# A change to a kernel

A Trainium2 kernel in Tile. Each change is traced through the code before it is run; then its result is given, and at the end why.

## The inputs

From the reference program:

~~~python
kernel_name = 'mk_adaln_d2_jaxref_r4_6d61d8'
~~~

The reference program's inputs, by name, type and shape:

~~~text
L0_attn_query: float32 [4, 2048, 256]
L0_attn_Wq: float32 [256, 256]
L0_attn_bq: float32 [256]
L0_attn_Wk: float32 [256, 256]
L0_attn_bk: float32 [256]
L0_attn_Wv: float32 [256, 256]
L0_attn_bv: float32 [256]
L0_attn_Wo: float32 [256, 256]
L0_attn_bo: float32 [256]
L0_attn_proj: float32 [16, 64, 16]
L0_ffn_Wr: float32 [48, 256]
L0_ffn_W1: float32 [48, 4, 256, 256]
L0_ffn_b1: float32 [48, 4, 256]
L0_ffn_W2: float32 [48, 4, 256, 64]
L0_ffn_b2: float32 [48, 4, 64]
L0_c: float32 [4, 256]
L0_wmod: float32 [256, 1536]
L1_attn_A_log: float32 [16, 256]
L1_attn_B: float32 [16, 256]
L1_attn_C: float32 [256, 16]
L1_attn_D: float32 [256]
L1_ffn_W_r: float32 [256, 256]
L1_ffn_W_k: float32 [256, 256]
L1_ffn_W_v: float32 [256, 256]
L1_ffn_mu_r: float32 [256]
L1_ffn_mu_k: float32 [256]
L1_c: float32 [4, 256]
L1_wmod: float32 [256, 1536]
~~~

## The kernel

This version passes the check below.

~~~python
from contextlib import ExitStack
import concourse.bass as bass
import concourse.tile as tile
from concourse import mybir
from concourse.masks import make_identity
from concourse._compat import with_exitstack
F32 = mybir.dt.float32
I32 = mybir.dt.int32
BF16 = mybir.dt.bfloat16
AF = mybir.ActivationFunctionType
ALU = mybir.AluOpType
AX = mybir.AxisListType
PSUM = bass.MemoryType.PSUM
DRAM = bass.MemoryType.DRAM
P = 128
B, N, D = 4, 2048, 256
H, DH, J = 16, 16, 64
NE, CAP, NS, M, KO = 48, 256, 4, 256, 64
T = B * N
NB = 4
NT = 4
KC = D // P
NST = 16
NCH = N // P
CG = 32
EPS_LN = 1e-5
EPS_FEAT = 1e-4
EPS_DEN = 0.01
RATIO = J ** -0.5
C_SEL, C_SLOT, C_EROW, C_IOTA, C_PAIR, C_SHIFT, C_LAG, C_SIGN, C_BACK, C_CARRY, C_TURN, C_END = \
    0, 8, 10, 58, 186, 314, 442, 571, 700, 702, 766, 894
class Net:
    def __init__(self, ctx, tc, a, out):
        self.ctx, self.tc, self.nc, self.a, self.out = ctx, tc, tc.nc, a, out
    def setup(self):
        nc, tc, a = self.nc, self.tc, self.a
        cp = self.cp = self.ctx.enter_context(tc.tile_pool(name="const", bufs=1))
        self.dram = self.ctx.enter_context(tc.tile_pool(name="dram", bufs=1, space=DRAM))
        self.stat = self.ctx.enter_context(tc.tile_pool(name="stat", bufs=2))
        self.x = cp.tile([P, T // P, D], F32, name="x")
        self.xs = []
        xv = a["x"].rearrange("(g t p) c -> g p t c", p=P, t=NT)
        for g in range(B * NB):
            xt = self.x[:, g * NT:(g + 1) * NT, :]
            nc.sync.dma_start(out=xt, in_=xv[g])
            self.xs.append(xt)
        self.cst = cp.tile([P, C_END], F32, name="cst")
        nc.scalar.dma_start(out=self.cst, in_=a["cst"])
        self.ident = cp.tile([P, P], F32, name="ident")
        make_identity(nc, self.ident)
        self.ones = cp.tile([P, P], F32, name="ones")
        nc.vector.memset(self.ones, 1.0)
        self.lneps = cp.tile([P, 1], F32, name="lneps")
        nc.vector.memset(self.lneps, EPS_LN)
        self.modT, self.sc = [], []
        with tc.tile_pool(name="modw", bufs=1) as mw, tc.tile_pool(name="modp", bufs=2, space=PSUM) as mp:
            for l in range(2):
                cT = mw.tile([P, KC, B], F32, name=f"cT{l}")
                nc.scalar.dma_start(out=cT, in_=a[f"c{l}"])
                sg = mw.tile([P, KC, B], F32, name=f"sg{l}")
                nc.scalar.activation(sg, cT, AF.Sigmoid)
                sc = cp.tile([P, KC, B], F32, name=f"sc{l}")
                nc.vector.tensor_mul(sc, cT, sg)
                wm = mw.tile([P, KC, 6 * D], F32, name=f"wm{l}")
                nc.scalar.dma_start(out=wm, in_=a[f"wmod{l}"])
                ps = mp.tile([P, 12, B], F32, name="ps_mod")
                for j in range(12):
                    for kc in range(KC):
                        nc.tensor.matmul(ps[:, j, :], wm[:, kc, j * P:(j + 1) * P], sc[:, kc, :],
                                         start=kc == 0, stop=kc == KC - 1)
                mt = cp.tile([P, 12, B], F32, name=f"modT{l}")
                nc.vector.tensor_copy(mt, ps)
                for j in (2, 8):
                    nc.vector.tensor_scalar(mt[:, j:j + 2, :], ps[:, j:j + 2, :], 1.0, None, ALU.add)
                self.clip(mw, mt[:, 4:6, :], ps[:, 4:6, :], [P, 2, B])
                self.modT.append(mt)
                self.sc.append(sc)
    def clip(self, pool, out, g, shape):
        nc = self.nc
        sign = pool.tile(shape, F32, name="clip_s")
        nc.vector.tensor_scalar(sign, g, 0.0, 2.0, ALU.is_ge, ALU.mult)
        mag = pool.tile(shape, F32, name="clip_m")
        nc.vector.tensor_copy(mag, g)
        nc.vector.scalar_tensor_tensor(mag, mag, -1.0, mag, ALU.mult, ALU.max)
        nc.vector.tensor_scalar(mag, mag, 0.25, None, ALU.max)
        nc.vector.scalar_tensor_tensor(out, sign, 1.0, mag, ALU.subtract, ALU.mult)
    def rows(self, pool, psum, l, idx, kind, name):
        nc = self.nc
        bc = pool.tile([P, B, D], F32, name=name, bufs=1)
        with self.tc.tile_pool(name=f"rows_{name}", bufs=1) as tmp:
            w = tmp.tile([P, KC, D], F32, name="wrow")
            nc.scalar.dma_start(out=w, in_=self.a[f"wmod{l}"][:, :, idx * D:(idx + 1) * D])
            sc = tmp.tile([P, KC, B, P], F32, name="scrow")
            nc.vector.tensor_copy(sc, self.sc[l].unsqueeze(3).to_broadcast([P, KC, B, P]))
            for b in range(B):
                ps = psum.tile([P, 512], F32, name="mm")
                for kc in range(KC):
                    nc.tensor.matmul(ps[:, 0:D], sc[:, kc, b, :], w[:, kc, :],
                                     start=kc == 0, stop=kc == KC - 1)
                if kind == "plus1":
                    nc.vector.tensor_scalar(bc[:, b, :], ps[:, 0:D], 1.0, None, ALU.add)
                elif kind == "clip":
                    self.clip(tmp, bc[:, b, :], ps[:, 0:D], [P, D])
                else:
                    nc.vector.tensor_copy(bc[:, b, :], ps[:, 0:D])
        return bc
    def norm_stats(self, b):
        nc = self.nc
        mv = self.stat.tile([P, NB * NT, 2], F32, name="mv")
        for g in range(NB):
            for i in range(NT):
                st = self.stat.tile([P, 6], F32, name="bnst", bufs=4)
                nc.vector.bn_stats(st, self.xs[b * NB + g][:, i, :])
                nc.vector.bn_aggr(mv[:, g * NT + i, :], st)
        sd = self.stat.tile([P, NB * NT], F32, name="sd")
        nc.scalar.activation(sd, mv[:, :, 1], AF.Sqrt, bias=self.lneps)
        rs = self.stat.tile([P, NB * NT], F32, name="rs")
        nc.vector.reciprocal(rs, sd)
        return mv, rs
    def norm_T(self, pool, psum, b, l, first, dst):
        nc = self.nc
        mv, rs = self.norm_stats(b)
        mt = self.modT[l]
        for g in range(NB):
            hT = dst(g)
            xh = pool.tile([P, NT, D], F32, name="xh", bufs=2)
            for i in range(NT):
                t = g * NT + i
                nc.vector.tensor_scalar(xh[:, i, :], self.xs[b * NB + g][:, i, :], mv[:, t, 0:1], rs[:, t:t + 1],
                                        ALU.subtract, ALU.mult)
            for kc in range(KC):
                ps = psum.tile([P, 512], F32, name="mm")
                for i in range(NT):
                    nc.tensor.transpose(ps[:, i * P:(i + 1) * P], xh[:, i, kc * P:(kc + 1) * P], self.ident)
                nc.scalar.activation(hT[:, kc, :], ps, AF.Identity,
                                     bias=mt[:, first + kc, b:b + 1], scale=mt[:, first + 2 + kc, b:b + 1])
            yield g
    def attention(self):
        nc, tc, a, ident, ones = self.nc, self.tc, self.a, self.ident, self.ones
        sel = self.cst[:, C_SEL:C_SEL + 8]
        with ExitStack() as own:
            def pool(name, bufs, **k):
                return own.enter_context(tc.tile_pool(name=name, bufs=bufs, **k))
            aw = pool("aw", 1)
            pmm = pool("pmm", 2, space=PSUM)
            ga = self.rows(aw, pmm, 0, 2, "clip", "ga")
            ab, a2, a3 = pool("ab", 1), pool("a2", 2), pool("a3", 3)
            pbig, pacc = pool("pbig", 2, space=PSUM), pool("pacc", 1, space=PSUM)
            W = {}
            for n in ("Wq", "Wk", "Wv", "Wo"):
                W[n] = aw.tile([P, KC, D], F32, name=n)
                nc.scalar.dma_start(out=W[n], in_=a[n])
            bqk = aw.tile([P, 2, KC], F32, name="bqk")
            nc.scalar.dma_start(out=bqk[:, 0, :], in_=a["bq"])
            nc.scalar.dma_start(out=bqk[:, 1, :], in_=a["bk"])
            bvo = aw.tile([P, 2, D], F32, name="bvo")
            nc.scalar.dma_start(out=bvo[:, 0, :], in_=a["bv"].partition_broadcast(P))
            nc.scalar.dma_start(out=bvo[:, 1, :], in_=a["bo"].partition_broadcast(P))
            pj = aw.tile([P, KC, 512], F32, name="pj")
            nc.scalar.dma_start(out=pj, in_=a["proj"])
            nc.vector.tensor_scalar(pj, pj, float(DH) ** -0.25, None, ALU.mult)
            epsc = aw.tile([P, P], F32, name="epsc")
            nc.vector.memset(epsc, EPS_FEAT)
            def project(hT, w, which, dst):
                sq = a2.tile([P, KC, 512], F32, name="sq")
                for mo in range(KC):
                    ps = pmm.tile([P, 512], F32, name="mm")
                    for kc in range(KC):
                        nc.tensor.matmul(ps, W[w][:, kc, mo * P:(mo + 1) * P], hT[:, kc, :],
                                         start=kc == 0, stop=kc == KC - 1)
                    bias = bqk[:, which, mo:mo + 1]
                    nc.scalar.activation(sq[:, mo, :], ps, AF.Square, bias=bias)
                    nc.vector.tensor_scalar(dst[:, mo, :], ps, bias, None, ALU.add)
                return sq
            def norms(sq, dst):
                ps = pmm.tile([P, 512], F32, name="mm")
                for i in range(NT):
                    for kc in range(KC):
                        c0 = i * H + kc * 8
                        nc.tensor.matmul(ps[:, c0:c0 + 8], sq[:, kc, i * P:(i + 1) * P], sel, start=True, stop=True)
                nc.vector.tensor_copy(dst, ps[:, 0:NT * H].rearrange("p (t h) -> p t h", h=H))
            def features(xT, i, bias):
                ps = pbig.tile([P, H, J], F32, name="big")
                for kc in range(KC):
                    nc.tensor.matmul(ps[:, kc * 8:(kc + 1) * 8, :], xT[:, kc, i * P:(i + 1) * P], pj[:, kc, :],
                                     start=True, stop=True)
                if callable(bias):
                    bias = bias(ps)
                e = a3.tile([P, H, J], F32, name="e")
                nc.vector.tensor_tensor(e, ps, bias.unsqueeze(2).to_broadcast([P, H, J]), ALU.subtract)
                nc.scalar.activation(e, e, AF.Exp)
                return e
            for b in range(B):
                hTs = []
                def block(g):
                    hTs.append(a2.tile([P, KC, 512], F32, name="hT"))
                    return hTs[-1]
                steps = self.norm_T(a2, pmm, b, 0, 0, block)
                qT = ab.tile([P, KC, N], F32, name="qT")
                qd = a2.tile([P, NB * NT, H], F32, name="qd")
                kT = ab.tile([P, KC, N], F32, name="kT")
                kd = a2.tile([P, NB * NT, H], F32, name="kd")
                va = ab.tile([P, NB * NT, 8, 33], F32, name="va")
                nc.gpsimd.memset(va[:, :, :, 32:33], 1.0)
                mk = a2.tile([P, 8, NB], F32, name="mk")
                for blk in range(NB):
                    next(steps)
                    hT = hTs[blk]
                    kblk = kT[:, :, blk * 512:(blk + 1) * 512]
                    norms(project(hT, "Wk", 1, kblk), kd[:, blk * NT:(blk + 1) * NT, :])
                    norms(project(hT, "Wq", 0, qT[:, :, blk * 512:(blk + 1) * 512]), qd[:, blk * NT:(blk + 1) * NT, :])
                    for i in range(NT):
                        ps = pmm.tile([P, 512], F32, name="mm")
                        t = blk * NT + i
                        for kc in range(KC):
                            nc.tensor.matmul(ps[:, 0:D], hT[:, kc, i * P:(i + 1) * P], W["Wv"][:, kc, :],
                                             start=kc == 0, stop=kc == KC - 1)
                        nc.vector.tensor_tensor(va[:, t, :, 0:32], ps[:, 0:D].rearrange("p (c d) -> p c d", d=32),
                                                bvo[:, 0, :].rearrange("p (c d) -> p c d", d=32), ALU.add)
                    for c in range(0, 8, 2):
                        ps = pbig.tile([P, 2, 512], F32, name="big")
                        for u in range(2):
                            cc = (c + u) % 4
                            nc.tensor.matmul(ps[:, u, :], pj[:, c // 4, cc * P:(cc + 1) * P], kblk[:, c // 4, :],
                                             start=True, stop=True)
                        nc.vector.tensor_reduce(mk[:, c:c + 2, blk], ps, AX.X, ALU.max)
                mk8 = a2.tile([P, 8], F32, name="mk8")
                nc.vector.tensor_reduce(mk8, mk, AX.X, ALU.max)
                ps = pmm.tile([P, 512], F32, name="mm")
                nc.tensor.transpose(ps[0:8, 0:P], mk8, ident)
                st = a2.tile([8, 2], F32, name="st")
                nc.vector.tensor_reduce(st, ps[0:8, 0:P].rearrange("p (i j) -> p i j", j=J), AX.X, ALU.max)
                se = a2.tile([8, 8, 2], F32, name="se")
                nc.vector.tensor_tensor(se, ident[0:8, 0:8].unsqueeze(2).to_broadcast([8, 8, 2]),
                                        st.unsqueeze(1).to_broadcast([8, 8, 2]), ALU.mult)
                ps = pmm.tile([P, 512], F32, name="mm")
                nc.tensor.matmul(ps[:, 0:H], ones[0:8, :], se.rearrange("p c i -> p (c i)"), start=True, stop=True)
                kb = a2.tile([P, NB * NT, H], F32, name="kb")
                nc.vector.tensor_tensor(kb, kd, ps[:, 0:H].unsqueeze(1).to_broadcast([P, NB * NT, H]), ALU.add)
                kvp = pacc.tile([P, 8, 33], F32, name="kvp")
                vsp = pacc.tile([P, 8, 33], F32, name="vsp")
                last = NB * NT - 1
                for t in range(NB * NT):
                    e = features(kT, t, kb[:, t, :]).rearrange("p h j -> p (h j)")
                    for c in range(8):
                        nc.tensor.matmul(kvp[:, c, :], e[:, c * P:(c + 1) * P], va[:, t, c, :],
                                         start=t == 0 and c == 0, stop=t == last and c == 7, skip_group_check=True)
                    nc.tensor.matmul(vsp, epsc, va[:, t, :, :], start=t == 0, stop=t == last)
                vs = a2.tile([P, 8, 33], F32, name="vs")
                nc.scalar.copy(vs, vsp)
                kv = a2.tile([P, 8, 34], F32, name="kv")
                nc.gpsimd.memset(kv, 0.0)
                for i in range(2):
                    r = slice(i * 64, (i + 1) * 64)
                    nc.vector.scalar_tensor_tensor(kv[r, :, i * 16:(i + 1) * 16], kvp[r, :, i * 16:(i + 1) * 16], RATIO,
                                                   vs[r, :, i * 16:(i + 1) * 16], ALU.mult, ALU.add)
                    nc.vector.scalar_tensor_tensor(kv[r, :, 32 + i:33 + i], kvp[r, :, 32:33], RATIO,
                                                   vs[r, :, 32:33], ALU.mult, ALU.add)
                ps = pmm.tile([P, 512], F32, name="mm")
                nc.tensor.matmul(ps[:, 0:272], epsc, kv.rearrange("p c d -> p (c d)"), start=True, stop=True)
                cv = a2.tile([P, 8, 34], F32, name="cv")
                nc.scalar.copy(cv, ps[:, 0:272].rearrange("p (c d) -> p c d", d=34))
                for blk in range(NB):
                    xt = self.xs[b * NB + blk]
                    for i in range(NT):
                        t = blk * NT + i
                        def bias(ps):
                            qm = a2.tile([P, H], F32, name="qm")
                            nc.vector.tensor_reduce(qm, ps, AX.X, ALU.max)
                            qb = a2.tile([P, H], F32, name="qb")
                            nc.vector.tensor_add(qb, qm, qd[:, t, :])
                            return qb
                        e = features(qT, t, bias).rearrange("p h j -> p (h j)")
                        pt = pbig.tile([P, 8, P], F32, name="big")
                        for c in range(8):
                            nc.tensor.transpose(pt[:, c, :], e[:, c * P:(c + 1) * P], ident)
                        eT = a2.tile([P, 8, P], F32, name="eT")
                        nc.scalar.copy(eT, pt)
                        ps = pmm.tile([P, 512], F32, name="mm")
                        for c in range(8):
                            nc.tensor.matmul(ps[:, c * 34:(c + 1) * 34], eT[:, c, :], kv[:, c, :], start=True, stop=True)
                        nd = a2.tile([P, 8, 34], F32, name="nd")
                        nc.vector.scalar_tensor_tensor(nd, ps[:, 0:272].rearrange("p (c d) -> p c d", d=34), RATIO,
                                                       cv, ALU.mult, ALU.add)
                        rd = a2.tile([P, 8, 2], F32, name="rd")
                        nc.vector.tensor_scalar(rd, nd[:, :, 32:34], EPS_DEN, None, ALU.max)
                        nc.vector.reciprocal(rd, rd)
                        o = a2.tile([P, 8, 2, DH], F32, name="o")
                        nc.vector.tensor_tensor(o, nd[:, :, 0:32].rearrange("p c (i d) -> p c i d", d=DH),
                                                rd.unsqueeze(3).to_broadcast([P, 8, 2, DH]), ALU.mult)
                        of = o.rearrange("p c i d -> p (c i d)")
                        ps = pmm.tile([P, 512], F32, name="mm")
                        for kc in range(KC):
                            nc.tensor.transpose(ps[:, kc * P:(kc + 1) * P], of[:, kc * P:(kc + 1) * P], ident)
                        oT = a2.tile([P, D], F32, name="oT")
                        nc.scalar.copy(oT, ps[:, 0:D])
                        ps = pmm.tile([P, 512], F32, name="mm")
                        for kc in range(KC):
                            nc.tensor.matmul(ps[:, 0:D], oT[:, kc * P:(kc + 1) * P], W["Wo"][:, kc, :],
                                             start=kc == 0, stop=kc == KC - 1)
                        y = a2.tile([P, D], F32, name="y")
                        nc.vector.tensor_tensor(y, ps[:, 0:D], bvo[:, 1, :], ALU.add)
                        nc.gpsimd.tensor_mul(y, y, ga[:, b, :])
                        nc.gpsimd.tensor_add(xt[:, i, :], xt[:, i, :], y)
    def experts(self):
        nc, tc, a, ident, ones = self.nc, self.tc, self.a, self.ident, self.ones
        cst = self.cst
        slot = cst[:, C_SLOT:C_SLOT + 2]
        iota = cst[:, C_IOTA:C_IOTA + P]
        HN = T // 2
        NBK = T // P
        hd = self.dram.tile([T, D], F32, name="hd")
        acc = self.dram.tile([T, D], F32, name="acc")
        tab = self.dram.tile([NE * NBK, 2 * P], F32, name="tab")
        cend = self.dram.tile([NE, NBK], F32, name="cend")
        with tc.tile_pool(name="ew", bufs=2) as ew, tc.tile_pool(name="ep", bufs=1) as ep:
            blk = ep.tile([P, 2, NE], F32, name="blk")
            ridx = ep.tile([P, 2, NE], I32, name="ridx")
            def weights(e):
                w1 = ew.tile([P, NS, KC, M], F32, name="w1")
                nc.sync.dma_start(out=w1, in_=a["W1"][e])
                w2 = ew.tile([P, NS, KC, KO], F32, name="w2")
                nc.sync.dma_start(out=w2, in_=a["W2"][e])
                b2 = ew.tile([1, D], F32, name="b2")
                nc.sync.dma_start(out=b2, in_=a["b2"][e:e + 1, :])
                return w1, w2, b2
            with tc.tile_pool(name="tk", bufs=1) as tk, tc.tile_pool(name="t2", bufs=2) as t2, \
                    tc.tile_pool(name="tp", bufs=3, space=PSUM) as tp:
                lg = tk.tile([P, HN], F32, name="lg")
                with tc.tile_pool(name="lnw", bufs=1) as lw:
                    cb = self.rows(lw, tp, 0, 4, "plus1", "cb")
                    sb = self.rows(lw, tp, 0, 3, "plain", "sb")
                    wr = lw.tile([P, KC, 64], F32, name="wr")
                    nc.scalar.dma_start(out=wr, in_=a["Wr"])
                    zero = lw.tile([P, NT, D], F32, name="zero")
                    nc.gpsimd.memset(zero, 0.0)
                    hv = hd.rearrange("(g t p) c -> g p t c", p=P, t=NT)
                    av = acc.rearrange("(g t p) c -> g p t c", p=P, t=NT)
                    for b in range(B):
                        mv, rs = self.norm_stats(b)
                        for g in range(NB):
                            n = b * NB + g
                            h = lw.tile([P, NT, D], F32, name="h", bufs=2)
                            for i in range(NT):
                                t = g * NT + i
                                nc.vector.scalar_tensor_tensor(h[:, i, :], self.xs[n][:, i, :], mv[:, t, 0:1],
                                                               cb[:, b, :], ALU.subtract, ALU.mult)
                                nc.vector.scalar_tensor_tensor(h[:, i, :], h[:, i, :], rs[:, t:t + 1],
                                                               sb[:, b, :], ALU.mult, ALU.add)
                            nc.sync.dma_start(out=hv[n], in_=h)
                            nc.scalar.dma_start(out=av[n], in_=zero)
                            hT = lw.tile([P, KC, 512], F32, name="hTe", bufs=2)
                            for kc in range(KC):
                                ps = tp.tile([P, 512], F32, name="mm")
                                for i in range(NT):
                                    nc.tensor.transpose(ps[:, i * P:(i + 1) * P], h[:, i, kc * P:(kc + 1) * P], ident)
                                nc.scalar.copy(hT[:, kc, :], ps)
                            r = slice(64 * (n // 8), 64 * (n // 8) + 64)
                            ps = tp.tile([P, 512], F32, name="mm")
                            for kc in range(KC):
                                nc.tensor.matmul(ps[r, :], wr[:, kc, :], hT[:, kc, :], start=kc == 0, stop=kc == KC - 1)
                            nc.scalar.activation(lg[r, (n % 8) * 512:(n % 8 + 1) * 512], ps[r, :], AF.Identity)
                with tc.tile_pool(name="tb", bufs=5) as tb:
                    def big(dt=F32):
                        return tb.tile([P, HN], dt, name="bigrow", tag="bigrow")
                    self.route(tk, t2, tp, big, lg, tab, cend)
                    cB = big()[:, 0:NE * NBK]
                    nc.sync.dma_start(out=cB, in_=cend.rearrange("e k -> (e k)").partition_broadcast(P))
                    for sh in range(2):
                        le = big()[:, 0:NE * NBK]
                        nc.vector.tensor_scalar(le, cB, slot[:, sh:sh + 1], None, ALU.is_le)
                        nc.vector.tensor_reduce(blk[:, sh, :], le.rearrange("p (e k) -> p e k", k=NBK), AX.X, ALU.add)
                        nc.vector.tensor_tensor(ridx[:, sh, :], blk[:, sh, :], cst[:, C_EROW:C_EROW + NE], ALU.add)
            with tc.tile_pool(name="e2", bufs=2) as e2, tc.tile_pool(name="e4", bufs=4) as e4, \
                    tc.tile_pool(name="gx", bufs=1) as gx, \
                    tc.tile_pool(name="pt", bufs=2, space=PSUM) as pt, \
                    tc.tile_pool(name="ph", bufs=3, space=PSUM) as ph, \
                    tc.tile_pool(name="py", bufs=2, space=PSUM) as py:
                b1 = gx.tile([P, NE, NS, KC], F32, name="b1")
                nc.scalar.dma_start(out=b1, in_=a["b1"])
                tok = gx.tile([P, 2, NE], I32, name="tok")
                wt = gx.tile([P, 2, NE], F32, name="wt")
                def find(e):
                    xg = []
                    for sh in range(2):
                        g = e4.tile([P, 2 * P], F32, name="g")
                        nc.gpsimd.indirect_dma_start(
                            out=g, out_offset=None, in_=tab[:, :],
                            in_offset=bass.IndirectOffsetOnAxis(ap=ridx[:, sh, e:e + 1], axis=0))
                        junk = e4.tile([P, P], F32, name="junk")
                        cnt = e4.tile([P, 1], F32, name="cnt")
                        nc.vector.tensor_scalar(junk, g[:, 0:P], slot[:, sh:sh + 1], None, ALU.is_le, ALU.add,
                                                accum_out=cnt)
                        nc.vector.scalar_tensor_tensor(tok[:, sh, e:e + 1], blk[:, sh, e:e + 1], float(P), cnt,
                                                       ALU.mult, ALU.add)
                        junk2 = e4.tile([P, P], F32, name="junk2")
                        nc.vector.scalar_tensor_tensor(junk2, iota, cnt, g[:, P:2 * P], ALU.is_equal, ALU.mult,
                                                       accum_out=wt[:, sh, e:e + 1])
                        x = e4.tile([P, D], F32, name="xg", bufs=6)
                        nc.gpsimd.indirect_dma_start(
                            out=x, out_offset=None, in_=hd[:, :],
                            in_offset=bass.IndirectOffsetOnAxis(ap=tok[:, sh, e:e + 1], axis=0))
                        xg.append(x)
                    return xg
                ahead = [find(0), find(1)]
                for e in range(NE):
                    if e == 4:
                        self.taps()
                    w1, w2, b2 = weights(e)
                    xg = ahead.pop(0)
                    if e + 2 < NE:
                        ahead.append(find(e + 2))
                    ps = pt.tile([P, KC, CAP], F32, name="xt")
                    for kc in range(KC):
                        for sh in range(2):
                            nc.tensor.transpose(ps[:, kc, sh * P:(sh + 1) * P], xg[sh][:, kc * P:(kc + 1) * P], ident)
                    xT = e2.tile([P, KC, CAP], F32, name="xT")
                    nc.vector.tensor_copy(xT, ps)
                    hg = e2.tile([P, NS, KC, CAP], F32, name="hg")
                    for s in range(NS):
                        ps = ph.tile([P, KC, CAP], F32, name="h")
                        for mo in range(KC):
                            for kc in range(KC):
                                nc.tensor.matmul(ps[:, mo, :], w1[:, s, kc, mo * P:(mo + 1) * P], xT[:, kc, :],
                                                 start=kc == 0, stop=kc == KC - 1)
                        for mo in range(KC):
                            nc.scalar.activation(hg[:, s, mo, :], ps[:, mo, :], AF.Gelu, bias=b1[:, e, s, mo:mo + 1])
                    ps = py.tile([P, 2, D], F32, name="y")
                    for sh in range(2):
                        for s in range(NS):
                            col = slice(s * KO, (s + 1) * KO)
                            nc.tensor.matmul(ps[:, sh, col], ones[0:1, :], b2[:, col], start=True, stop=False)
                            for mo in range(KC):
                                nc.tensor.matmul(ps[:, sh, col], hg[:, s, mo, sh * P:(sh + 1) * P], w2[:, s, mo, :],
                                                 start=False, stop=mo == KC - 1)
                    for sh in range(2):
                        ys = e4.tile([P, D], F32, name="ys")
                        nc.vector.tensor_scalar(ys, ps[:, sh, :], wt[:, sh, e:e + 1], None, ALU.mult)
                        nc.gpsimd.indirect_dma_start(
                            out=acc[:, :], out_offset=bass.IndirectOffsetOnAxis(ap=tok[:, sh, e:e + 1], axis=0),
                            in_=ys, in_offset=None, compute_op=ALU.add)
            with tc.tile_pool(name="er", bufs=3) as er, tc.tile_pool(name="epp", bufs=2, space=PSUM) as epp:
                gb = self.rows(er, epp, 0, 5, "clip", "gb")
                av = acc.rearrange("(g t p) c -> g p t c", p=P, t=NT)
                for n in range(B * NB):
                    r = er.tile([P, NT, D], F32, name="r")
                    nc.sync.dma_start(out=r, in_=av[n])
                    nc.vector.tensor_tensor(r, r, gb[:, n // NB, :].unsqueeze(1).to_broadcast([P, NT, D]), ALU.mult)
                    nc.gpsimd.tensor_add(self.xs[n], self.xs[n], r)
    def route(self, tk, t2, tp, big, lg, tab, cend):
        nc, ident, ones, cst = self.nc, self.ident, self.ones, self.cst
        pair = cst[:, C_PAIR:C_PAIR + P]
        shift = cst[:, C_SHIFT:C_SHIFT + P]
        NBK = T // P
        def cross(mat, col):
            ps = tp.tile([P, 512], F32, name="mm")
            nc.tensor.matmul(ps[:, 0:1], mat, col, start=True, stop=True)
            return ps[:, 0:1]
        def column(name):
            return t2.tile([P, 1], F32, name=name)
        mx = column("mx")
        nc.vector.tensor_reduce(mx, lg, AX.X, ALU.max)
        ps = tp.tile([P, 512], F32, name="mm")
        nc.tensor.transpose(ps[0:1, 0:P], mx, ident)
        mr = tk.tile([1, 2, P], F32, name="mr")
        nc.scalar.copy(mr[:, 0, :], ps[0:1, 0:P])
        for i in range(2):
            nc.vector.tensor_max(mr[:, 1, i * 64:(i + 1) * 64], mr[:, 0, 0:64], mr[:, 0, 64:P])
        ps = tp.tile([P, 512], F32, name="mm")
        nc.tensor.matmul(ps[:, 0:1], mr[:, 1, :], ones[0:1, 0:1], start=True, stop=True)
        nm = column("nm")
        nc.vector.tensor_scalar(nm, ps[:, 0:1], -1.0, None, ALU.mult)
        u = big()
        nc.scalar.activation(u, lg, AF.Exp, bias=nm)
        bits = lg.bitcast(I32)
        key = big(I32)
        nc.vector.tensor_scalar(key, bits, 31, -2147483648, ALU.arith_shift_right, ALU.bitwise_or)
        nc.vector.tensor_tensor(key, key, bits, ALU.bitwise_xor)
        half = big(I32)
        nc.vector.tensor_scalar(half, key, 16, None, ALU.logical_shift_right)
        hi = big()
        nc.vector.tensor_copy(hi, half)
        nc.vector.tensor_scalar(half, key, 65535, None, ALU.bitwise_and)
        lo = big()
        nc.vector.tensor_copy(lo, half)
        def largest(v, start):
            t = column("thr")
            nc.vector.memset(t, start)
            cand = column("cand")
            nc.vector.memset(cand, start + 32768.0)
            junk = tk.tile([P, T // 2], BF16, name="junkrow")
            for bit in range(15, -1, -1):
                cnt = column("cnt_r")
                nc.vector.tensor_scalar(junk, v, cand, None, ALU.is_ge, ALU.add, accum_out=cnt)
                tot = cross(pair, cnt)
                inc = column("inc")
                nc.vector.tensor_scalar(inc, tot, float(CAP), float(1 << bit), ALU.is_ge, ALU.mult)
                if bit:
                    cand = column("cand")
                    nc.vector.scalar_tensor_tensor(cand, inc, float(1 << (bit - 1)), t, ALU.add, ALU.add)
                tn = column("thr")
                nc.vector.tensor_add(tn, t, inc)
                t = tn
            return t
        t1 = largest(hi, 0.0)
        eq = big()
        nc.vector.tensor_scalar(eq, hi, t1, None, ALU.is_equal)
        v = big()
        nc.vector.scalar_tensor_tensor(v, lo, 1.0, eq, ALU.add, ALU.mult)
        nc.vector.tensor_scalar(eq, hi, t1, 70000.0, ALU.is_gt, ALU.mult)
        nc.vector.tensor_add(v, v, eq)
        t3 = largest(v, 1.0)
        ngt, neq, nsel, den = (column(n) for n in ("ngt", "neq", "nsel", "den"))
        gt = big()
        nc.vector.tensor_scalar(gt, v, t3, None, ALU.is_gt, ALU.add, accum_out=ngt)
        eq = big()
        nc.vector.tensor_scalar(eq, v, t3, None, ALU.is_equal, ALU.add, accum_out=neq)
        need = column("need")
        nc.vector.tensor_scalar(need, cross(pair, ngt), -1.0, float(CAP), ALU.mult, ALU.add)
        off = column("off")
        nc.vector.tensor_copy(off, cross(shift, neq))
        one = ones[:, 0:1].to_broadcast([P, T // 2])
        rank = big()
        nc.vector.tensor_tensor_scan(rank, one, eq, off, ALU.mult, ALU.add)
        nc.vector.scalar_tensor_tensor(eq, rank, need, eq, ALU.is_le, ALU.mult)
        sel = big()
        nc.vector.scalar_tensor_tensor(sel, gt, 1.0, eq, ALU.mult, ALU.add, accum_out=nsel)
        off = column("off")
        nc.vector.tensor_copy(off, cross(shift, nsel))
        cum = big()
        nc.vector.tensor_tensor_scan(cum, one, sel, off, ALU.mult, ALU.add)
        w = big()
        nc.vector.scalar_tensor_tensor(w, u, 1.0, sel, ALU.mult, ALU.mult, accum_out=den)
        rden = column("rden")
        nc.vector.reciprocal(rden, cross(pair, den))
        nc.vector.tensor_scalar(w, w, rden, None, ALU.mult)
        ce = tk.tile([P, NBK // 2], F32, name="ce")
        nc.vector.tensor_copy(ce, cum.rearrange("p (k i) -> p k i", i=P)[:, :, P - 1])
        tv = tab.rearrange("(e h k) c -> h e k c", e=NE, h=2)
        cv = cend.rearrange("e (h k) -> h e k", h=2)
        for h in range(2):
            r = slice(64 * h, 64 * h + NE)
            nc.sync.dma_start(out=cv[h], in_=ce[r, :])
            nc.sync.dma_start(out=tv[h][:, :, 0:P], in_=cum[r, :].rearrange("p (k i) -> p k i", i=P))
            nc.scalar.dma_start(out=tv[h][:, :, P:2 * P], in_=w[r, :].rearrange("p (k i) -> p k i", i=P))
    def taps(self):
        nc, tc, a = self.nc, self.tc, self.a
        self.kr = self.dram.tile([D, 2 * P], F32, name="kr")
        self.gk = self.dram.tile([D, NST, P], F32, name="gk")
        lag = self.cst[:, C_LAG:C_LAG + P + 1]
        sign = self.cst[:, C_SIGN:C_SIGN + P + 1]
        sh = [P, NST, P + 1]
        with tc.tile_pool(name="taps", bufs=1) as tp:
            ssm = tp.tile([P, 3, KC, NST], F32, name="ssm")
            for i, n in enumerate(("A_log", "Bs", "Cs")):
                nc.scalar.dma_start(out=ssm[:, i, :, :], in_=a[n])
            dd = tp.tile([P, KC], F32, name="dd")
            nc.scalar.dma_start(out=dd, in_=a["Dd"])
            cbw = tp.tile([P, KC, NST], F32, name="cbw")
            nc.vector.tensor_mul(cbw, ssm[:, 1, :, :], ssm[:, 2, :, :])
            for c in range(KC):
                e = tp.tile(sh, F32, name="etap")
                nc.vector.tensor_tensor(e, ssm[:, 0, c, :].unsqueeze(2).to_broadcast(sh),
                                        lag.unsqueeze(1).to_broadcast(sh), ALU.mult)
                nc.scalar.activation(e, e, AF.Exp)
                nc.vector.tensor_tensor(e, e, cbw[:, c, :].unsqueeze(2).to_broadcast(sh), ALU.mult)
                nc.vector.tensor_tensor(e, e, sign.unsqueeze(1).to_broadcast(sh), ALU.mult)
                k = tp.tile([P, 2 * P], F32, name="ktap")
                nc.gpsimd.memset(k, 0.0)
                nc.vector.tensor_reduce(k[:, P:2 * P], e[:, :, 0:P].rearrange("p s l -> p l s"), AX.X, ALU.add)
                nc.vector.tensor_tensor(k[:, P:P + 1], k[:, P:P + 1], dd[:, c:c + 1], ALU.add)
                nc.scalar.dma_start(out=self.kr[c * P:(c + 1) * P, :], in_=k)
                nc.scalar.dma_start(out=self.gk[c * P:(c + 1) * P, :, :], in_=e[:, :, 1:P + 1])
    def ssm(self):
        nc, tc, a, cst = self.nc, self.tc, self.a, self.cst
        carry = cst[:, C_CARRY:C_CARRY + T // P]
        with ExitStack() as own:
            def pool(name, bufs, **k):
                return own.enter_context(tc.tile_pool(name=name, bufs=bufs, **k))
            hp, gp = pool("sh", 1), pool("sg", 1)
            h = hp.tile([P, D, B, NCH + 1], F32, name="hch")
            nc.gpsimd.memset(h[:, :, :, 0:1], 0.0)
            pn = pool("pn", 1, space=PSUM)
            ga = self.rows(gp, pn, 1, 2, "clip", "ga1")
            with tc.tile_pool(name="sn", bufs=2) as sn:
                cb = self.rows(sn, pn, 1, 1, "plus1", "cb1")
                sb = self.rows(sn, pn, 1, 0, "plain", "sb1")
                for b in range(B):
                    mv, rs = self.norm_stats(b)
                    nb = self.stat.tile([P, NB * NT], F32, name="nb")
                    nc.vector.scalar_tensor_tensor(nb, mv[:, :, 0], -1.0, rs, ALU.mult, ALU.mult)
                    for g in range(NB):
                        xh = sn.tile([P, NT, D], F32, name="xh")
                        for i in range(NT):
                            t = g * NT + i
                            nc.scalar.activation(xh[:, i, :], self.xs[b * NB + g][:, i, :], AF.Identity,
                                                 bias=nb[:, t:t + 1], scale=rs[:, t:t + 1])
                        for i in range(0, NT, 2):
                            ps = pn.tile([P, 2, D], F32, name="turn")
                            nc.tensor.matmul(ps, cst[:, C_TURN:C_TURN + P], xh[:, i:i + 2, :], start=True, stop=True)
                            k = 1 + g * NT + i
                            hm = sn.tile([P, 2, D], F32, name="hm")
                            nc.vector.tensor_tensor(hm, ps, cb[:, b, :].unsqueeze(1).to_broadcast([P, 2, D]), ALU.mult)
                            nc.vector.tensor_tensor(h[:, :, b, k:k + 2].rearrange("p c t -> p t c"), hm,
                                                    sb[:, b, :].unsqueeze(1).to_broadcast([P, 2, D]), ALU.add)
            tt, s2 = pool("tt", 5), pool("s2", 2)
            py, pst = pool("py", 5, space=PSUM), pool("pst", 1, space=PSUM)
            dk = gp.tile([P, D // 4], F32, name="dk")
            nc.scalar.dma_start(out=dk, in_=a["A_quad"])
            nc.scalar.activation(dk, dk, AF.Exp, scale=float(P))
            NG = CG // 4
            for G in range(D // CG):
                c0 = G * CG
                taps = []
                for q in range(4):
                    t = tt.tile([P, 8, P], F32, name="tap")
                    src = bass.AP(tensor=self.kr.tensor, offset=self.kr.offset + (c0 + q * 8) * 2 * P + 1,
                                  ap=[[1, P], [2 * P, 8], [1, P]])
                    nc.sync.dma_start(out=t, in_=src)
                    taps.append(t)
                gt = s2.tile([P, NG, P], F32, name="gt")
                for j in range(4):
                    nc.sync.dma_start(out=gt[32 * j:32 * j + NST, :, :],
                                      in_=self.gk[c0 + j:c0 + CG:4, :, :].rearrange("g s l -> s g l"))
                rt = s2.tile([P, (CG + 1) * NST], F32, name="rt")
                nc.scalar.dma_start(
                    out=rt, in_=a["A_row"][c0 * NST:(c0 + CG + 1) * NST].partition_broadcast(P))
                nc.scalar.activation(rt, rt, AF.Exp, scale=cst[:, C_BACK:C_BACK + 1])
                nc.vector.tensor_scalar(rt, rt, cst[:, C_BACK + 1:C_BACK + 2], None, ALU.mult)
                ps = pst.tile([P, NG, B, NCH], F32, name="st")
                for g in range(NG):
                    for j in range(4):
                        c = 4 * g + j
                        nc.tensor.matmul(ps[32 * j:32 * (j + 1), g, :, :], rt[:, c * NST:c * NST + 32],
                                         h[:, c0 + c, :, 0:NCH], start=g == 0, stop=g == NG - 1, skip_group_check=True)
                d0 = s2.tile([P, NG, T // P], F32, name="d0")
                nc.vector.tensor_tensor(d0, dk[:, G * NG:(G + 1) * NG].unsqueeze(2).to_broadcast([P, NG, T // P]),
                                        carry.unsqueeze(1).to_broadcast([P, NG, T // P]), ALU.mult)
                st = s2.tile([P, NG, B, NCH], F32, name="stt")
                nc.vector.tensor_tensor_scan(st.rearrange("p g b k -> p (g b k)"), d0.rearrange("p g k -> p (g k)"),
                                             ps.rearrange("p g b k -> p (g b k)"), 0.0, ALU.mult, ALU.add)
                ys = [py.tile([P, NG, B, NCH], F32, name="y") for _ in range(4)]
                for j in range(4):
                    for g in range(NG):
                        c = 4 * g + j
                        nc.tensor.matmul(ys[j][:, g, :, :], taps[c // 8][:, c % 8, :], h[:, c0 + c, :, 1:NCH + 1],
                                         start=g == 0, stop=False, skip_group_check=True)
                for g in range(NG):
                    for j in range(4):
                        r = slice(32 * j, 32 * j + NST)
                        nc.tensor.matmul(ys[j][:, g, :, :], gt[r, g, :], st[r, g, :, :],
                                         start=False, stop=g == NG - 1, skip_group_check=True)
                for j in range(4):
                    yo = s2.tile([P, NG, B, NCH], F32, name="yo")
                    gac = ga[:, :, c0 + j:c0 + CG:4].rearrange("p b g -> p g b")
                    nc.vector.tensor_tensor(yo, ys[j], gac.unsqueeze(3).to_broadcast([P, NG, B, NCH]), ALU.mult)
                    xc = self.x[:, :, c0 + j:c0 + CG:4].rearrange("p k g -> p g k")
                    nc.vector.tensor_tensor(xc, xc, yo.rearrange("p g b k -> p g (b k)"), ALU.add)
    def mix(self):
        nc, tc, a = self.nc, self.tc, self.a
        with ExitStack() as own:
            def pool(name, bufs, **k):
                return own.enter_context(tc.tile_pool(name=name, bufs=bufs, **k))
            lw = pool("lw", 1)
            pm = pool("pm", 4, space=PSUM)
            gb = self.rows(lw, pm, 1, 5, "clip", "gb1")
            lh, l2 = pool("lh", 2), pool("l2", 2)
            W = {}
            for n in ("W_r", "W_k", "W_v"):
                W[n] = lw.tile([P, KC, D], F32, name=n)
                nc.scalar.dma_start(out=W[n], in_=a[n])
            mu = lw.tile([P, 2, KC], F32, name="mu")
            nc.scalar.dma_start(out=mu[:, 0, :], in_=a["mu_r"])
            nc.scalar.dma_start(out=mu[:, 1, :], in_=a["mu_k"])
            for b in range(B):
                hT = lh.tile([P, KC, N + 1], F32, name="hT1")
                nc.gpsimd.memset(hT[:, :, 0:1], 0.0)
                list(self.norm_T(l2, pm, b, 1, 6, lambda g: hT[:, :, 1 + g * 512:1 + (g + 1) * 512]))
                for blk in range(NB):
                    xt = self.xs[b * NB + blk]
                    prev = hT[:, :, blk * 512:(blk + 1) * 512]
                    dl = l2.tile([P, KC, 512], F32, name="dl")
                    nc.gpsimd.tensor_sub(dl, hT[:, :, blk * 512 + 1:(blk + 1) * 512 + 1], prev)
                    xrk = []
                    for w in range(2):
                        xm = l2.tile([P, KC, 512], F32, name=f"xm{w}")
                        for kc in range(KC):
                            nc.vector.scalar_tensor_tensor(xm[:, kc, :], dl[:, kc, :], mu[:, w, kc:kc + 1],
                                                           prev[:, kc, :], ALU.mult, ALU.add)
                        xrk.append(xm)
                    xr, xk = xrk
                    ka = l2.tile([P, KC, 512], F32, name="ka")
                    for mo in range(KC):
                        ps = pm.tile([P, 512], F32, name="mm")
                        for kc in range(KC):
                            nc.tensor.matmul(ps, W["W_k"][:, kc, mo * P:(mo + 1) * P], xk[:, kc, :],
                                             start=kc == 0, stop=kc == KC - 1)
                        nc.scalar.activation(ka[:, mo, :], ps, AF.Relu)
                        nc.gpsimd.tensor_mul(ka[:, mo, :], ka[:, mo, :], ka[:, mo, :])
                    ob = l2.tile([P, NT, D], F32, name="ob")
                    for i in range(NT):
                        ps = pm.tile([P, 512], F32, name="mm")
                        for j, (l, w) in enumerate(((xr, "W_r"), (ka, "W_v"))):
                            for kc in range(KC):
                                nc.tensor.matmul(ps[:, j * D:(j + 1) * D], l[:, kc, i * P:(i + 1) * P], W[w][:, kc, :],
                                                 start=kc == 0, stop=kc == KC - 1)
                        r = l2.tile([P, D], F32, name="r")
                        nc.scalar.activation(r, ps[:, 0:D], AF.Sigmoid)
                        nc.vector.tensor_tensor(ob[:, i, :], ps[:, D:2 * D], r, ALU.mult)
                        nc.gpsimd.tensor_mul(ob[:, i, :], ob[:, i, :], gb[:, b, :])
                        nc.gpsimd.tensor_add(ob[:, i, :], ob[:, i, :], xt[:, i, :])
                    n = b * NB + blk
                    nc.sync.dma_start(out=self.out.rearrange("(g t p) c -> g p t c", p=P, t=NT)[n], in_=ob)
@with_exitstack
def adaln_kernel(ctx: ExitStack, tc: tile.TileContext, a, out):
    net = Net(ctx, tc, a, out)
    net.setup()
    net.attention()
    net.experts()
    net.ssm()
    net.mix()
def _arrays(i):
    import numpy as np
    def f(n):
        return np.asarray(i[n])
    def halves(w, n=P):
        return np.ascontiguousarray(np.moveaxis(w.reshape(KC, n, -1), 1, 0)).reshape((n, KC) + w.shape[1:])
    out = {"x": f("L0_attn_query").reshape(T, D)}
    for n, src in (("Wq", "L0_attn_Wq"), ("Wk", "L0_attn_Wk"), ("Wv", "L0_attn_Wv"), ("Wo", "L0_attn_Wo"),
                   ("W_r", "L1_ffn_W_r"), ("W_k", "L1_ffn_W_k"), ("W_v", "L1_ffn_W_v")):
        out[n] = halves(f(src).T)
    for n in ("bq", "bk"):
        out[n] = halves(f("L0_attn_" + n))
    for n in ("bv", "bo"):
        out[n] = f("L0_attn_" + n)
    proj = f("L0_attn_proj")
    pj = np.zeros((KC, 8, DH, 8, J), proj.dtype)
    for h in range(H):
        pj[h // 8, h % 8, :, h % 8, :] = proj[h].T
    out["proj"] = np.ascontiguousarray(np.moveaxis(pj.reshape(KC, P, 8 * J), 1, 0))
    wr = np.zeros((D, 64), np.float32)
    wr[:, 0:NE] = f("L0_ffn_Wr").T
    out["Wr"] = halves(wr)
    out["W1"] = np.ascontiguousarray(f("L0_ffn_W1").reshape(NE, NS, KC, P, M).transpose(0, 3, 1, 2, 4))
    out["W2"] = np.ascontiguousarray(f("L0_ffn_W2").reshape(NE, NS, KC, P, KO).transpose(0, 3, 1, 2, 4))
    out["b1"] = np.ascontiguousarray(f("L0_ffn_b1").reshape(NE, NS, KC, P).transpose(3, 0, 1, 2))
    out["b2"] = f("L0_ffn_b2").reshape(NE, D)
    for l in range(2):
        out[f"c{l}"] = halves(f(f"L{l}_c").T)
        out[f"wmod{l}"] = halves(f(f"L{l}_wmod"))
    al = f("L1_attn_A_log")
    out["A_log"] = halves(al.T)
    out["A_row"] = np.append(al.T.reshape(-1), np.zeros(NST, al.dtype))
    aq = np.zeros((4, 32, D // 4), al.dtype)
    aq[:, 0:NST, :] = al.reshape(NST, D // 4, 4).transpose(2, 0, 1)
    out["A_quad"] = aq.reshape(P, D // 4)
    out["Bs"] = halves(f("L1_attn_B").T)
    out["Cs"] = halves(f("L1_attn_C"))
    out["Dd"] = halves(f("L1_attn_D"))
    out["mu_r"] = halves(f("L1_ffn_mu_r"))
    out["mu_k"] = halves(f("L1_ffn_mu_k"))
    p = np.arange(P)
    cst = np.zeros((P, C_END), np.float32)
    cst[:, C_SEL:C_SEL + 8] = 0.5 * DH ** -0.5 * (p[:, None] // DH == np.arange(8)[None, :])
    cst[:, C_SLOT:C_SLOT + 2] = p[:, None] + P * np.arange(2)[None, :]
    cst[:, C_EROW:C_EROW + NE] = (T // P) * np.arange(NE)[None, :]
    cst[:, C_IOTA:C_IOTA + P] = p[None, :]
    cst[:, C_PAIR:C_PAIR + P] = p[:, None] % 64 == p[None, :] % 64
    cst[:, C_SHIFT:C_SHIFT + P] = p[:, None] + 64 == p[None, :]
    lag = np.arange(P + 1)
    cst[:, C_LAG:C_LAG + P + 1] = lag[None, :]
    cst[:, C_SIGN:C_SIGN + P + 1] = 1.0 - 2.0 * (lag % 2)[None, :]
    cst[:, C_BACK] = p
    cst[:, C_BACK + 1] = 1.0 - 2.0 * (p % 2)
    cst[:, C_TURN:C_TURN + P] = p[:, None] + p[None, :] == P - 1
    cst[:, C_CARRY:C_CARRY + T // P] = (np.arange(T // P) % NCH > 0)[None, :] * (p % 32 < NST)[:, None]
    out["cst"] = cst
    return {n: np.ascontiguousarray(v) for n, v in out.items()}
def _program(arrays, body=adaln_kernel):
    import concourse.bacc as _bacc
    nc = _bacc.Bacc("TRN2", target_bir_lowering=False, num_devices=1)
    args = {n: nc.dram_tensor(f"in_{n}_dram", v.shape, mybir.dt.from_np(v.dtype), kind="ExternalInput").ap()
            for n, v in arrays.items()}
    out = nc.dram_tensor("out_0_dram", (T, D), F32, kind="ExternalOutput").ap()
    with tile.TileContext(nc) as tc:
        body(tc, args, out)
    return nc
def kernel(**inputs):
    from concourse.bass_utils import run_bass_kernel_spmd as _run
    arrays = _arrays(inputs)
    nc = _program(arrays)
    r = _run(nc, [{f"in_{n}_dram": v for n, v in arrays.items()}], core_ids=[0])
    return r.results[0]["out_0_dram"].reshape(B, N, D)
~~~

## The check

Each version is built for the chip and then run in the instruction-level simulator with its race detector on. The run must end, and the outputs must be finite and agree with the reference within bounds. A version can fail by a data race, a semaphore race, a deadlock, NaN or inf, wrong values, a read of memory that it has not written, or a refusal by the build. The simulator fills memory that was never written with NaN and refuses most reads of bytes that still belong to an earlier tile. Tile gives a tile its slot at its first write; tiles of one tag take their slots in the order in which the code first writes them, while other ready work may be reordered; a deadlock over slots is found when the kernel is built. The race detector takes semaphore waits and drains, with what follows from them, as order. Queue order serves between TensorE's matmuls and transposes, except in the row-tile case below; on another engine it does not order a compute instruction's write after an earlier compute instruction's read, whatever the distance. It also counts as data races, when nothing orders them, two engines on one PSUM bank and 32-partition quadrant, reads included; two matmuls from different row tiles of one tiling mode into one bank and quadrant; and two Pool instructions in which different Q7 cores both read or both write the same 16 partitions, the cores being counted from each operand's start partition. A wait on an engine's compute instruction covers its earlier compute instructions. Most reads of SBUF or PSUM bytes last written under another tensor's name are refused, padding included.

## Change 1, to the kernel above

~~~diff
--- before.py
+++ after.py
@@ -23,6 +23,7 @@
 NST = 16
 NCH = N // P
 CG = 32
+NTAP = 5
 EPS_LN = 1e-5
 EPS_FEAT = 1e-4
 EPS_DEN = 0.01
@@ -603,7 +604,9 @@
                             nc.vector.tensor_tensor(hm, ps, cb[:, b, :].unsqueeze(1).to_broadcast([P, 2, D]), ALU.mult)
                             nc.vector.tensor_tensor(h[:, :, b, k:k + 2].rearrange("p c t -> p t c"), hm,
                                                     sb[:, b, :].unsqueeze(1).to_broadcast([P, 2, D]), ALU.add)
-            tt, s2 = pool("tt", 5), pool("s2", 2)
+            s2 = pool("s2", 2)
+            tap = gp.tile([P, NTAP, 8, P], F32, name="tap")
+            nc.gpsimd.memset(tap[0:64, :, :, 0:64], 0.0)
             py, pst = pool("py", 5, space=PSUM), pool("pst", 1, space=PSUM)
             dk = gp.tile([P, D // 4], F32, name="dk")
             nc.scalar.dma_start(out=dk, in_=a["A_quad"])
@@ -613,10 +616,11 @@
                 c0 = G * CG
                 taps = []
                 for q in range(4):
-                    t = tt.tile([P, 8, P], F32, name="tap")
-                    src = bass.AP(tensor=self.kr.tensor, offset=self.kr.offset + (c0 + q * 8) * 2 * P + 1,
-                                  ap=[[1, P], [2 * P, 8], [1, P]])
-                    nc.sync.dma_start(out=t, in_=src)
+                    t = tap[:, (4 * G + q) % NTAP, :, :]
+                    src = bass.AP(tensor=self.kr.tensor, offset=self.kr.offset + (c0 + q * 8) * 2 * P + 65,
+                                  ap=[[1, 64], [2 * P, 8], [1, P]])
+                    nc.sync.dma_start(out=t[64:P, :, :], in_=src)
+                    nc.scalar.copy(t[0:64, :, 64:P], t[64:P, :, 0:64])
                     taps.append(t)
                 gt = s2.tile([P, NG, P], F32, name="gt")
                 for j in range(4):
@@ -640,16 +644,19 @@
                 nc.vector.tensor_tensor_scan(st.rearrange("p g b k -> p (g b k)"), d0.rearrange("p g k -> p (g k)"),
                                              ps.rearrange("p g b k -> p (g b k)"), 0.0, ALU.mult, ALU.add)
                 ys = [py.tile([P, NG, B, NCH], F32, name="y") for _ in range(4)]
+                halves = slice(0, 64), slice(64, P)
                 for j in range(4):
                     for g in range(NG):
                         c = 4 * g + j
-                        nc.tensor.matmul(ys[j][:, g, :, :], taps[c // 8][:, c % 8, :], h[:, c0 + c, :, 1:NCH + 1],
-                                         start=g == 0, stop=False, skip_group_check=True)
+                        for o in halves:
+                            nc.tensor.matmul(ys[j][o, g, :, :], taps[c // 8][:, c % 8, o], h[:, c0 + c, :, 1:NCH + 1],
+                                             start=g == 0, stop=False, skip_group_check=True)
                 for g in range(NG):
                     for j in range(4):
                         r = slice(32 * j, 32 * j + NST)
-                        nc.tensor.matmul(ys[j][:, g, :, :], gt[r, g, :], st[r, g, :, :],
-                                         start=False, stop=g == NG - 1, skip_group_check=True)
+                        for o in halves:
+                            nc.tensor.matmul(ys[j][o, g, :, :], gt[r, g, o], st[r, g, :, :],
+                                             start=False, stop=g == NG - 1, skip_group_check=True)
                 for j in range(4):
                     yo = s2.tile([P, NG, B, NCH], F32, name="yo")
                     gac = ga[:, :, c0 + j:c0 + CG:4].rearrange("p b g -> p g b")
~~~

### Trace

1. The hunks in order.
- `NTAP = 5`: a new constant.
- Pool `tt` (tag "tap", 5 slots) goes. One SBUF tile `tap` [128, 5, 8, 128] fp32 comes from `gp` (bufs 1), with a GpSimd memset of `tap[0:64, :, :, 0:64]`.
- The tap load: slot `(4*G+q) % 5`; the DMA fills only partitions 64..127 from offset +65; a ScalarE copy fills `t[0:64, :, 64:128]` from `t[64:128, :, 0:64]`.
- The tap matmuls and the state matmuls are each split into two of M=64, writing PSUM partitions 0..63 and 64..127 of `ys[j]`.

2. What did the old tile hold? `kr` rows are 256 wide. `nc.gpsimd.memset(k, 0.0)` leaves columns 0..127 zero, and `k[:, P:2 * P]` holds lags 0..127. The old source was `offset + (c0+q*8)*256 + 1` with `ap=[[1,P],[2P,8],[1,P]]`, so t[p,c,l] = kr[c0+8q+c, 1+p+l]. The index runs from 1 to 255, and the value is nonzero only for p+l ≥ 127.

3. Does the new tile hold the same numbers?
- DMA: t[64+p', c, l] = kr[.., 65+p'+l] = kr[.., 1+p+l] with p = 64+p'. It matches. The largest index is 65+63+127 = 255, inside the row. At the last trip G=7, q=3, c=7 the row is 224+24+7 = 255 and the element is 255·256+255 = 65535, the last of `kr`.
- Partitions 0..63, l in 0..63: the index 1+p+l is at most 127, which is always zero, and the memset supplies that.
- Partitions 0..63, l = 64+l': the wanted value is kr[65+p+l']. The copy reads t[64+p, c, l'] = kr[65+p+l'], the same. Sample p=63, l'=0: index 128, lag 0, and the old index was 1+63+64 = 128.
All four blocks agree with step 2.

4. Who writes each byte of `tap` before its first read? The memset covers [0:64, all 5 slots, 8, 0:64], once, and nothing overwrites it later. The DMA covers [64:128, slot, 8, 0:128] and the copy covers [0:64, slot, 8, 64:128]. Together these fill a slot, all under the name `tap`. The copy reads only bytes the DMA wrote just before it in program order, and Tile tracks that read-after-write in the tile's access history.

5. Slot reuse by hand. G=0 uses slots 0,1,2,3. G=1 uses 4,0,1,2. G=4 uses 16..19 mod 5 = 1,2,3,4. G=7 uses 28..31 mod 5 = 3,4,0,1. The four slots of a group are always distinct, so no load overwrites a tap that the same group still needs. The G=1, q=1 DMA into slot 0 follows in program order G=0's matmuls and copy reading slot 0. The wait that slot release gave before is now a write-after-read dependency on one tile, for which Tile emits semaphores. Every edge points forward in program order, and removing `tt` removes a slot wait without adding one, so no cycle forms.

6. Space. The old pool held 5 × 8 × 128 × 4 = 20480 bytes per partition, and the new tile is 20480 bytes. The difference is timing: `gp` is open while `sn` is. If `gp` is sized for all its tiles from its opening, the `sn` phase needs:
- const: x 65536, cst 3576, ident and ones 1024, small tiles under 1 KiB, about 71 KiB in all
- stat: about 1 KiB
- `hch`: 256·4·17·4 = 69632
- gp: ga1 4096 + dk 256 + tap 20480
- sn: cb1 4096, sb1 4096, xh 2×4096, hm 2×2048 = 20480
- - rows tmp: 2048 + 4096
The sum is about 193 KiB against the roughly 208 KiB usable. That is more than 5 KiB clear, and the later phase is unchanged.

7. Is the ScalarE copy legal? Input starts at partition 64 and output at partition 0, each with 64 partitions, both fp32 in SBUF, both starting on a quadrant boundary. The Trainium skill, "SBUF — State Buffer", states that each operand carries its own start address, takes its partitions from dim 0, and that the instruction carries one channel count. Here dim 0 is a plain partition slice and the later dims [8, 64] step within the row. The free size is 512. Source and destination bytes are disjoint. The Trainium skill does not say whether the builder restricts such a shift for ScalarE, so this remains the open risk. Its ScalarE neighbours are the group's other tap copies, on other slots of `tap`, DMA issues, and activations on other tiles such as `activation(rt, rt, AF.Exp, ...)`.

8. The memset. It is one Pool instruction on partitions 0..63, shape [64, 5, 8, 64]. Its Pool neighbour is `memset(h[:, :, :, 0:1], 0.0)`, which also starts at partition 0, so the same cores write the same 16-partition groups. Bytes inherited from `sn`, if any, come through Tile's release of the earlier tiles.

9. Written-bits of `ys[j]`. The shape [128, 8, 4, 16] fp32 is 2048 bytes, one bank each. The Trainium skill, "PSUM — Partial Sum Buffer", states that a first matmul clears bits over the bank on only the quadrants it writes.
- g=0, o=0:64, `start=True`: clears quadrants 0–1 and writes columns 0..63.
- g=0, o=64:128, `start=True`: clears quadrants 2–3 and leaves the first half's bits alone.
- g=1..7, `start=False`: columns 64g..64g+63 find clear bits and overwrite.
- The state loop finds every bit set in all four quadrants and adds.
M=64 fills whole quadrants, so the page's warning about inactive partitions does not arise. Each element is one tap product plus one state product, as before.

10. Operand shapes and tile positions. The tap matmul has lhsT [128, 64], rhs [128, 4, 16] and out [64, 4, 16] at partition 0 or 64. The state matmul has lhsT `gt[r, g, o]` [16, 64] and rhs `st[r, g]`, both starting at 32j, with out at 0 or 64. Rows start at 0/32/64/96 and columns at 0/64, which are the positions the Trainium skill, "TensorE: Matmul & The Clock Gate", allows. The `o` slice of lhsT columns matches the `o` slice of output partitions.

11. Row-tile conflict in a bank? In the state loop row tile j writes only `ys[j]`, and the four `ys` are live together, so they occupy four banks. The two halves share a bank but have the same row tile and different quadrants. The tap matmuls span all 128 rows and belong to a different tiling mode from the 16-row ones, so queue order serves between them. Across groups the five `py` slots rotate (G=1 takes a new slot and three used ones), so a bank changes row tile, but only after `tensor_tensor(yo, ys[j], ...)` has read it and released the slot. That puts semaphore waits between the two writers. The readers see a fully written bank.

12. Weighing. Values match (steps 2–3), every byte is written before its read (4), reuse is ordered (5), space fits (6), and the accumulation bits and banks hold (9, 11). No fault is certain. The riskiest new access is `nc.scalar.copy(t[0:64, :, 64:P], t[64:P, :, 0:64])`. Its data are closed by the `dma_start(out=t[64:P, :, :], in_=src)` line with offset +65, and a build refusal of the partition shift is the leftover possibility. The forecast is a pass.

Verdict before the run: it passes the check (chance of passing: 80 in 100).

### Result

The version passed the check. It also gave the right result on a Trainium2 chip.

## Why change 1 passed

A near version failed with a data race:

~~~text
PsumBankConflict: PSUM bank conflict (core 0): PE WRITE(y_13225) and the earlier PE WRITE(y_13225) both use PSUM bank 6, partitions 64-95, and nothing orders them: the earlier instruction is PE instruction #5455 and engine PE is only synchronized with PE instructions through #5402. PSUM collision: two Tensor Engine matmuls from different row tiles (stationary operands at SBUF partitions 64 and 0, tiling mode 64x64) write the same PSUM bank quadrant (partitions 64-127 and 64-127) without ordering. The PE array runs different row tiles of one tiling mode concurrently; on trn2 this is NRT error 1004 (PSUM_COLLISION) at 4 or more fp32 columns per matmul and silently wrong sums at 1-2 columns.
[cut]
~~~

From that version to this one (the hunks that bear on the fault; one other is left out):

~~~diff
--- before.py
+++ after.py
@@ -604,5 +605,7 @@
                             nc.vector.tensor_tensor(h[:, :, b, k:k + 2].rearrange("p c t -> p t c"), hm,
                                                     sb[:, b, :].unsqueeze(1).to_broadcast([P, 2, D]), ALU.add)
-            tt, s2 = pool("tt", 5), pool("s2", 2)
+            s2 = pool("s2", 2)
+            tap = gp.tile([P, NTAP, 8, P], F32, name="tap")
+            nc.gpsimd.memset(tap[0:64, :, :, 0:64], 0.0)
             py, pst = pool("py", 5, space=PSUM), pool("pst", 1, space=PSUM)
             dk = gp.tile([P, D // 4], F32, name="dk")
@@ -614,5 +617,5 @@
                 taps = []
                 for q in range(4):
-                    t = tt.tile([P, 8, P], F32, name="tap")
+                    t = tap[:, (4 * G + q) % NTAP, :, :]
                     src = bass.AP(tensor=self.kr.tensor, offset=self.kr.offset + (c0 + q * 8) * 2 * P + 65,
                                   ap=[[1, 64], [2 * P, 8], [1, P]])
@@ -642,22 +645,15 @@
                                              ps.rearrange("p g b k -> p (g b k)"), 0.0, ALU.mult, ALU.add)
                 ys = [py.tile([P, NG, B, NCH], F32, name="y") for _ in range(4)]
-                def tri(j, g, rows, out):
-                    c = 4 * g + j
-                    nc.tensor.matmul(ys[j][out, g, :, :], taps[c // 8][rows, c % 8, out],
-                                     h[rows, c0 + c, :, 1:NCH + 1], start=(j, out.start) not in begun,
-                                     stop=False, skip_group_check=True)
-                    begun.add((j, out.start))
-                begun = set()
-                late, early = slice(0, 64), slice(64, P)
-                early_o, late_o = slice(0, 64), slice(64, P)
-                for u, v in ((0, 1), (2, 3), (1, 0), (3, 2)):
+                halves = slice(0, 64), slice(64, P)
+                for j in range(4):
                     for g in range(NG):
-                        tri(u, g, late, late_o)
-                        tri(v, g, early, early_o)
-                        tri(v, g, early, late_o)
+                        c = 4 * g + j
+                        for o in halves:
+                            nc.tensor.matmul(ys[j][o, g, :, :], taps[c // 8][:, c % 8, o], h[:, c0 + c, :, 1:NCH + 1],
+                                             start=g == 0, stop=False, skip_group_check=True)
                 for g in range(NG):
                     for j in range(4):
                         r = slice(32 * j, 32 * j + NST)
-                        for o in (early_o, late_o):
+                        for o in halves:
                             nc.tensor.matmul(ys[j][o, g, :, :], gt[r, g, o], st[r, g, :, :],
                                              start=False, stop=g == NG - 1, skip_group_check=True)
~~~

The riskiest place is the writing of `ys[j]` once the tap product is split. The deciding rule is one that the check states, and the near version's message agrees with it: two matmuls from different row tiles of one tiling mode may not write one bank and quadrant with only queue order between them.

The near version skipped the zero block and split the contraction into 64-row pieces. `tri(u, g, late, late_o)` has its stationary operand at partition 0, `tri(v, g, early, late_o)` at partition 64, and both write PSUM partitions 64-127. Bank j=1, for example, gets the second form in pass (0, 1) and the first form in pass (1, 0). That matches the message: operands at 64 and 0, mode 64x64. Which j is bank 6 is not named.

This version keeps all 128 rows in `taps[c // 8][:, c % 8, o]`, so every tap matmul has the same row tile and only the output half changes. The full contraction reads the block [0:64, 0:64], which `nc.gpsimd.memset(tap[0:64, :, :, 0:64], 0.0)` writes once. The DMA and the copy leave that block alone, which is why the persistent `tap` tile replaces the rotating pool. In the state loop, row tile 32j writes only `ys[j]`. The chip run gave the right result.

The trace in hindsight. Step 11 decided it: the tap matmuls span all 128 rows, so a bank sees no second row tile of their mode, and each state row tile has its own bank. Steps 3 and 4 closed the zero block that this form needs. The sums of step 6 run high: its const items come to under 70 KiB, not 71, and all its items to about 189 KiB at most, not 193. Step 6 assumed how `gp` is sized, and the build found room. The doubt of step 7, a ScalarE copy from partition 64 to partition 0, is settled by the build and the chip run. Step 12 ranked that copy as the riskiest access; the near version has the same copy and failed on row tiles instead.

To carry over. When a matmul is split to skip a zero block, list for each PSUM bank and quadrant the start partitions of the stationary operands that write it: splitting the output columns keeps one row tile, splitting the contraction rows creates two. If the zero block stays in the product, check who writes it under the tile's name before the first read.
